# A change to a kernel

A Trainium2 kernel in raw Bass. Each change is traced through the code before it is run; then its result is given, and at the end why.

## The inputs

The reference program's inputs, by name, type and shape:

~~~text
x: float32 [3125, 256]
src: int32 [103125]
dst: int32 [103125]
edge_attr_8: float32 [103125, 8]
edge_weight: float32 [103125]
L0_gnn_Wq: float32 [256, 256]
L0_gnn_Wk: float32 [256, 256]
L0_gnn_Wv: float32 [256, 256]
L0_gnn_Wo: float32 [256, 256]
L0_ffn_router_w1: float32 [256, 128]
L0_ffn_router_b1: float32 [128]
L0_ffn_router_w2: float32 [128, 6]
L0_ffn_router_b2: float32 [6]
L0_ffn_expert_w1: float32 [6, 256, 256]
L0_ffn_expert_b1: float32 [6, 256]
L0_ffn_expert_w2: float32 [6, 256, 256]
L0_ffn_expert_b2: float32 [6, 256]
L0_ffn_expert_w3: float32 [6, 256, 256]
L0_ffn_expert_b3: float32 [6, 256]
L1_gnn_weight: float32 [256, 256]
L1_gnn_attn_l: float32 [4, 64]
L1_gnn_attn_r: float32 [4, 64]
L1_ffn_Wr: float32 [256, 8]
L1_ffn_br: float32 [8]
L1_ffn_W1: float32 [8, 256, 256]
L1_ffn_b1: float32 [8, 256]
L1_ffn_g1: float32 [8, 256]
L1_ffn_be1: float32 [8, 256]
L1_ffn_m1: float32 [8, 256]
L1_ffn_v1: float32 [8, 256]
L1_ffn_W2: float32 [8, 256, 256]
L1_ffn_b2: float32 [8, 256]
L1_ffn_g2: float32 [8, 256]
L1_ffn_be2: float32 [8, 256]
L1_ffn_m2: float32 [8, 256]
L1_ffn_v2: float32 [8, 256]
L1_ffn_Wo: float32 [8, 256, 256]
L1_ffn_bo: float32 [8, 256]
L2_gnn_W: float32 [2, 128, 256]
L2_gnn_b: float32 [2, 128]
L2_gnn_a: float32 [2, 256]
L2_ffn_weight: float32 [256, 256]
L2_ffn_bias: float32 [256]
L3_gnn_W: float32 [256, 256]
L3_gnn_b: float32 [256]
L3_ffn_gamma: float32 [256]
L3_ffn_beta: float32 [256]
L3_ffn_Wr: float32 [256, 8]
L3_ffn_br: float32 [8]
L3_ffn_W1: float32 [8, 256, 512]
L3_ffn_b1: float32 [8, 512]
L3_ffn_W2: float32 [8, 512, 256]
L3_ffn_b2: float32 [8, 256]
~~~

## The kernel

This version passes the check below. Parts that the changes do not touch are left out, as marked.

~~~python
import concourse.bass as bass
from concourse import mybir
from contextlib import ExitStack
fp32 = mybir.dt.float32
i32 = mybir.dt.int32
bf16 = mybir.dt.bfloat16
ALU = mybir.AluOpType
ACT = mybir.ActivationFunctionType
AX = mybir.AxisListType
P = 128
N = 3125
F = 256
E = 103125
TILES = -(-N // P)
NP = TILES * P
# ... lines 16 to 22 left out
    def sb(self, name, shape, dt=fp32):
        return self.ctx.enter_context(self.nc.sbuf_tensor(f"{self.name}_{name}", shape, dt))
    def ps(self, name, shape, dt=fp32):
        return self.ctx.enter_context(self.nc.psum_tensor(f"{self.name}_{name}", shape, dt))
    def sem(self, name):
        self.sems.append(self.nc.alloc_semaphore(f"{self.name}_{name}"))
        return self.sems[-1]
# ... lines 30 to 37 left out
    return bass.IndirectOffsetOnAxis(ap=ap, axis=0)
def projection_phase(nc, name, ident_dram, a_dram, w_drams, out_drams, res_dram=None, bias_dram=None,
# ... lines 40 to 43 left out
    with ExitStack() as ctx:
# ... lines 45 to 83 left out
        def store(sp, g):
            at = 0
            for i, o in enumerate(out_drams):
                sp.dma_start(rows(o, g, GROUP * P), og[:, :, at:at + o.shape[1]]).then_inc(stored[i], 16)
                at += o.shape[1]
        with nc.Block() as block:
# ... lines 90 to 115 left out
            def _(pool):
                pool.memset(epsb[:], EPS).then_inc(eps_set, 1)
                for sem in (xT_ready, product_ready, tile_out):
                    pool.sem_inc(sem, 1)
                if normalize:
                    pool.sem_inc(turned, 1)
                for sem in stored:
                    pool.sem_inc(sem, 16)
# ... lines 124 to 128 left out
            def _(act):
                act.wait_ge(eps_set, 1)
                with act.Fori(0, GROUPS) as g:
# ... lines 132 to 136 left out
                    act.activation(xT[:].rearrange("p t k n -> p (t k n)"), tp[:, 0:2 * GROUP * P],
                                   ACT.Copy).then_inc(xT_ready, 1)
# ... lines 139 to 212 left out
def moe_phase(nc, name, ident_dram, x_dram, out_dram, router, gate, w1, hidden_act, w2, w3, b3, inner_norm=None):
    Ex, _, H = w1.shape
    MB = H // P
# ... lines 216 to 219 left out
    with ExitStack() as ctx:
# ... lines 221 to 255 left out
        before = s.sb("before", [P, Ex, Ex])
# ... lines 257 to 325 left out
        for to, of in by_feature:
            feature_loads += [(to[:, e, :], of[e].rearrange("(m p) -> p m", p=P)) for e in range(Ex)]
        with nc.Block() as block:
            @block.sync
            def _(sp):
                sp.dma_start(x[:], rows(x_dram, 0, GROUP * P)).then_inc(x_loaded, 16)
                for to, of in loads:
                    sp.dma_start(to, of, allow_slow_non_contiguous=True).then_inc(const_loaded, 16)
                for to, of in feature_loads:
                    sp.dma_start(to, of, allow_slow_non_contiguous=True).then_inc(features_loaded, 16)
                for g in range(1, GROUPS):
                    sp.wait_ge(xn_ready, norms * g)
                    sp.dma_start(x[:], rows(x_dram, g, GROUP * P)).then_inc(x_loaded, 16)
                    for to, of in weight_loads[g - 1::GROUPS - 1]:
                        sp.dma_start(to, of).then_inc(weights_loaded, 16)
# ... lines 341 to 351 left out
            def _(pool):
# ... lines 353 to 356 left out
                for sem in (logits_ready, xT_ready, turned, hidden_ready, combined):
                    pool.sem_inc(sem, 1)
                pool.sem_inc(stored, 16)
            @block.scalar
            def _(act):
# ... lines 362 to 391 left out
                with act.Fori(0, GROUPS) as g:
                    j = 0
                    for e in range(Ex):
                        for layer, m_n in enumerate(sizes):
                            to = (h1, h2)[layer]
# ... lines 397 to 478 left out
            def _(dve):
# ... lines 480 to 499 left out
                with dve.Fori(0, GROUPS) as g:
                    dve.wait_ge(x_loaded, 16 * g + 16)
                    dve.wait_ge(turned, g + 1)
                    for i in range(norms):
                        of = x if i == 0 else xn
# ... lines 505 to 560 left out
                with dve.Fori(0, GROUPS) as g:
                    dve.drain()
                    dve.tensor_copy(gates[:], all_gates[:, bass.ds(g * GROUP, GROUP), :]).then_inc(gates_ready, 1)
# ... lines 564 to 585 left out
def sparse_moe_phase(nc, name, ident_dram, before_dram, x_dram, out_dram, sorted_dram, result_dram, router, gate, w1, act_1, b1,
                     w2, b2, w3, b3, inner_norm=None):
    Ex, _, H = w1.shape
    MB = H // P
# ... lines 590 to 592 left out
    BLOCKS = TILES + Ex
# ... lines 594 to 596 left out
    with ExitStack() as ctx:
        s = Scope(nc, ctx, name)
        ident = s.sb("ident", [P, P])
        earlier = s.sb("earlier", [P, P])
# ... lines 601 to 725 left out
        def blocks_of(eng, run):
            for e in range(Ex):
                first = eng.value_load(first_block[0:1, e:e + 1], min_val=0, max_val=BLOCKS - 1)
# ... lines 729 to 733 left out
        with nc.Block() as block:
            @block.sync
            def _(sp):
                sp.dma_start(x[:, tiles_of(0), :], rows(x_dram, 0, GROUP * P)).then_inc(x_loaded[0], 16)
                for to, of in consts:
                    sp.dma_start(to, of, allow_slow_non_contiguous=True).then_inc(const_loaded, 16)
                for g in range(1, GROUPS):
                    sp.dma_start(x[:, tiles_of(g), :], rows(x_dram, g, GROUP * P)).then_inc(x_loaded[g], 16)
                for to, of in weights:
                    sp.dma_start(to, of, allow_slow_non_contiguous=True).then_inc(weights_loaded, 16)
# ... lines 744 to 748 left out
                for e in range(Ex):
                    n = sp.value_load(rows_of[0:1, e:e + 1], min_val=0, max_val=NP)
                    sp.dma_start(sorted_dram[bass.ds(n + e * REGION, PAIR), :].rearrange("(a p) n -> p a n", p=P),
                                 zero[:].rearrange("p (a n) -> p a n", a=1).to_broadcast([P, 2, F])).then_inc(cleared, 16)
# ... lines 753 to 765 left out
            def _(pool):
# ... lines 767 to 772 left out
                pool.sem_inc(xs_turned, 1)
                pool.sem_inc(ys_ready, 1)
                pool.dma_start(primed[:], ident_dram[0:1, :]).then_inc(ys_stored, 16)
                def wait_apart(sem, value):
                    pool.wait_ge(sem, value)
                    pool.sem_inc(pool_waited, 1)
# ... lines 779 to 798 left out
            def _(act):
                act.wait_ge(pool_set, 1)
                act.wait_ge(const_loaded, 16 * len(consts))
                for step in range(GROUPS + 1):
# ... lines 803 to 810 left out
                    if step < GROUPS:
# ... lines 812 to 814 left out
                        act.activation(all_xT[:].rearrange("p k (t n) -> p t k n", n=P),
                                       pX[:, 0:2 * GROUP * P].rearrange("p (t k n) -> p t k n", k=2, n=P),
                                       ACT.Copy).then_inc(xT_ready, 1)
# ... lines 818 to 824 left out
                def run(e, b):
                    for j in range(HID):
                        act.wait_ge(hidden_product, b * HID + (j + 1))
                        if j < MB:
                            to, bias = h1[:, j, :], ha[:, e, j:j + 1]
                        else:
                            to, bias = h2[:, j - MB, :], hb[:, e, j - MB:j - MB + 1]
                        act.activation(to, pA[j][:, 0:PAIR], act_1, bias=bias).then_inc(hidden_ready, 1)
                blocks_of(act, run)
            @block.tensor
            def _(pe):
# ... lines 836 to 880 left out
                def run(e, b):
                    pe.wait_ge(xs_ready, b + 1)
                    for m in range(MB):
                        for k in range(2):
                            last = nc.tensor.matmul(pA[m][:, 0:PAIR], wa[:, e, k, m * P:(m + 1) * P], xT[:, k, :],
                                                    start=(k == 0), stop=(k == 1))
                        last.then_inc(hidden_product, 1)
                    pe.wait_ge(xs_loaded, b * 16 + 32)
                    turn()
                    if deep:
                        pe.wait_ge(hidden_ready, b * HID + MB)
                        for m in range(2):
                            for k in range(2):
                                last = nc.tensor.matmul(pA[MB + m][:, 0:PAIR], wb[:, e, k, m * P:(m + 1) * P], h1[:, k, :],
                                                        start=(k == 0), stop=(k == 1))
                            last.then_inc(hidden_product, 1)
                    pe.wait_ge(hidden_ready, b * HID + HID)
                    pe.wait_ge(ys_ready, b * 2 + 1)
                    for a in range(2):
                        for k in range(KC):
                            last = nc.tensor.matmul(pX[:, (a + 1) * 512:(a + 1) * 512 + F], last_h[:, k, a * P:(a + 1) * P],
                                                    wc[:, e, k, :], start=(k == 0), stop=(k == KC - 1))
                        last.then_inc(out_product, 1)
# ... lines 904 to 909 left out
            def _(dve):
# ... lines 911 to 914 left out
                def norm(g):
                    dve.wait_ge(x_loaded[g], 16)
                    for i in range(norms):
                        of = x if i == 0 else xn
# ... lines 919 to 940 left out
                def choose(g):
                    mine = tiles_of(g)
                    dve.wait_ge(logits_ready, g + 1)
                    dve.tensor_tensor(z[:], pA[2 + g % 2][:, 0:GROUP * Ex].rearrange("p (t e) -> p t e", e=Ex),
                                      rb[:].rearrange("p (a e) -> p a e", a=1).to_broadcast(wide), ALU.add).then_inc(logits_read, 1)
# ... lines 946 to 1072 left out
                def run(e, b):
                    copy_turned(b + 1)
                    for a in range(2):
                        dve.wait_ge(out_product, b * 2 + (a + 1))
                        if a == 0:
                            dve.wait_ge(ys_stored, b * 16 + 16)
                        dve.tensor_tensor(ys[:, a, :], pX[:, (a + 1) * 512:(a + 1) * 512 + F], bc[:, e, :], ALU.add)\
                            .then_inc(ys_ready, 1)
# ... lines 1081 to 1103 left out
def ffn3(nc, a, x, out, by_expert, by_block):
    p = "L3_ffn_"
    sparse_moe_phase(nc, "ffn3", a["ident"], a["before"], x, out, by_expert, by_block, (a[p + "Wr"], a[p + "br"]),
                     "top2_softmax", a[p + "W1"], ACT.Gelu, a[p + "b1"], None, None, a[p + "W2"], a[p + "b2"],
# ... lines 1108 to 1116 left out
def order_phase(nc, name, a, key_dram, order_dram, keys_dram, perm, counts, natural, place, main_bodies):
    BLOCK = 13
    BLOCKS = COLS // BLOCK
    assert BLOCKS * BLOCK == COLS and BLOCKS % 2 == 0
    with ExitStack() as ctx:
# ... lines 1122 to 1130 left out
        before = s.sb("before", [P, P])
# ... lines 1132 to 1156 left out
        hot_ready = [s.sem(f"hot_ready{u}") for u in range(2)]
# ... lines 1158 to 1170 left out
        with nc.Block() as block:
# ... lines 1172 to 1183 left out
            def _(pool):
                pool.iota(iota_low[:], [[1, P]], base=0, channel_multiplier=0, allow_small_or_imprecise_dtypes=True)
                pool.iota(node[:], [[P, ALL_TILES]], base=0, channel_multiplier=1)
# ... lines 1187 to 1190 left out
                for k in range(TILES):
                    if k == 0:
                        pool.wait_ge(record_ready, 1)
                    pool.indirect_dma_start(out=order_dram, in_=record[:, k, :], in_offset=None,
                                            out_offset=bass.IndirectOffsetOnAxis(ap=place[:, k:k + 1], axis=0))\
                        .then_inc(scattered, 16)
                pool.wait_ge(degf_ready, 1)
                pool.partition_all_reduce(most[:], degf[:], P, bass.bass_isa.ReduceOp.max).then_inc(most_ready, 1)
                pool.wait_ge(scattered, 16 * TILES)
            @block.tensor
            def _(pe):
                pe.wait_ge(zero_set, 1)
                for u in range(2):
                    pe.sem_inc(hot_used[u], 1)
                nc.tensor.matmul(p_deg[:, 0:TILES], zero[:], zero[:, 0:TILES], start=True, stop=False)
                with pe.Fori(0, BLOCKS // 2) as i:
                    for u in range(2):
                        pe.wait_ge(hot_ready[u], i + 1)
# ... lines 1209 to 1220 left out
            def _(dve):
# ... lines 1222 to 1232 left out
                with dve.Fori(0, BLOCKS // 2) as i:
                    for u in range(2):
                        dve.wait_ge(hot_used[u], i + 1)
                        at = bass.ds((i * 2 + u) * BLOCK, BLOCK)
                        dve.tensor_tensor(one_low[u][:], iota_low[:].rearrange("p (a n) -> p a n", a=1).to_broadcast([P, BLOCK, P]),
                                          low[:, at].rearrange("p (t a) -> p t a", a=1).to_broadcast([P, BLOCK, P]),
                                          ALU.is_equal)
                        dve.tensor_tensor(one_high[u][:], iota_low[:, 0:TILES].rearrange("p (a n) -> p a n", a=1).to_broadcast([P, BLOCK, TILES]),
                                          high[:, at].rearrange("p (t a) -> p t a", a=1).to_broadcast([P, BLOCK, TILES]),
                                          ALU.is_equal)
                        dve.drain().then_inc(hot_ready[u], 1)
# ... lines 1244 to 1310 left out
ALL_BODIES = TILES * MAIN + 2 * SETS + SETS
def find_edges(nc, s, perm, edges_dram, edges):
# ... lines 1313 to 1317 left out
    def gather(pool):
        pool.iota(slot[:], [[1, SLOTS]], base=0, channel_multiplier=0, allow_small_or_imprecise_dtypes=True)\
# ... lines 1320 to 1323 left out
    def compute(dve):
# ... lines 1325 to 1327 left out
        for g in range(GROUPS):
            mine = slice(g * GROUP, (g + 1) * GROUP)
            dve.tensor_tensor(pen[:], slot[:].rearrange("p (a s) -> p a s", a=1).to_broadcast([P, GROUP, SLOTS]),
                              degree[:, mine].rearrange("p (t a) -> p t a", a=1).to_broadcast([P, GROUP, SLOTS]), ALU.is_ge)
# ... lines 1332 to 1336 left out
            dve.tensor_tensor(bias, bias, pen[:].rearrange("p t (s a) -> p t s a", a=1).to_broadcast([P, GROUP, SLOTS, HEADS]),
# ... lines 1338 to 1340 left out
def attention_phase(nc, name, a, perm, main_bodies, edges, kv_dram, q_dram, state_dram):
    with ExitStack() as ctx:
# ... lines 1343 to 1359 left out
        first = s.sb("first", [P, ALL_BODIES])
# ... lines 1361 to 1387 left out
        with nc.Block() as block:
            @block.sync
            def _(sp):
                sp.dma_start(ident[:], a["ident"]).then_inc(const_loaded, 16)
                sp.wait_ge(plan_ready, 1)
                with sp.Fori(0, group_count(sp)) as g:
                    for k in range(SETS):
                        b = g * SETS + k
                        t = sp.value_load(tile_of[0:1, bass.ds(b, 1)], min_val=0, max_val=TILES)
                        sp.wait_ge(out_ready, b + 3)
                        sp.wait_ge(stored, 16 * b + 32)
                        sp.dma_start(state_dram[bass.ds(t * P, P), :], out[k % 2][:]).then_inc(stored, 16)
                sp.wait_ge(stored, group_count(sp) * (16 * SETS) + 32)
                sp.sem_inc(all_stored, 1)
            @block.gpsimd
            def _(pool):
                pool.iota(number[:], [[1, ALL_BODIES]], base=0, channel_multiplier=0, allow_small_or_imprecise_dtypes=True)
                pool.drain().then_inc(number_set, 1)
                for k in range(SETS):
                    pool.sem_inc(released[k], 1)
                pool.sem_inc(out_ready, 1)
                pool.sem_inc(stored, 32)
# ... lines 1410 to 1412 left out
                def wait_apart(sem, value):
                    pool.wait_ge(sem, value)
                    pool.sem_inc(pool_waited, 1)
# ... lines 1416 to 1424 left out
            def _(act):
                def piece(b):
                    return act.value_load(piece_of[0:1, bass.ds(b, 1)], min_val=0, max_val=TILES * MAIN - 1)
                def find_index(b, k):
                    at = piece(b)
                    act.activation(index[k][:], source[:, bass.ds(at * R, R), 0], ACT.Copy).then_inc(index_ready, 1)
                def stage(b, v):
                    at = piece(b)
                    act.activation(p_q[v][:, 0:F].rearrange("p (a n) -> p a n", a=1), q[:, bass.ds(at // MAIN, 1), :],
                                   ACT.Copy, scale=SCALE)
                    act.activation(prod[v][:, :, :, HD], bias[:, bass.ds(at * R, R), 1:EDGE], ACT.Copy).then_inc(staged, 1)
                def copy_sum(v):
                    act.activation(out[v][:, 0:MSG], p_msg[v][:, 0:MSG], ACT.Copy).then_inc(out_ready, 1)
# ... lines 1438 to 1442 left out
                with act.Fori(0, group_count(act)) as g:
                    for k in range(SETS):
# ... lines 1445 to 1448 left out
                        act.activation(score[1 - v][:, R, :], peak[v][:], ACT.Identity, bias=first[:, bass.ds(b + 1, 1)])
# ... lines 1450 to 1452 left out
                        act.activation(out[v][:, MSG:STATE], peak[v][:], ACT.Copy)
# ... lines 1454 to 1474 left out
            def _(dve):
                def over(ap, shape, pattern, **kw):
                    return ap.rearrange(pattern, **kw).to_broadcast(shape)
                def plan():
# ... lines 1479 to 1499 left out
                    dve.tensor_scalar(first[:], turn[:], 0.0, -BIG, ALU.is_equal, ALU.mult)
# ... lines 1501 to 1533 left out
def overflow_phase(nc, name, perm, counts, edges_dram, kv_dram, q_dram, state_dram):
    with ExitStack() as ctx:
# ... lines 1536 to 1561 left out
        def slots(eng, body):
            total = eng.value_load(counts[0:1, (ALL_TILES - 1) * 2 + EXTRA_BASE:(ALL_TILES - 1) * 2 + EXTRA_BASE + 1],
                                   min_val=0, max_val=E)
            with eng.If(total > 0):
                with eng.Fori(0, TILES) as t:
                    n = eng.value_load(counts[0:1, bass.ds(t * 2 + N_EXTRA, 1)], min_val=0, max_val=E)
                    base = eng.value_load(counts[0:1, bass.ds(t * 2 + EXTRA_BASE, 1)], min_val=0, max_val=E)
                    with eng.If(n > 0):
                        body(t, n, base)
        with nc.Block() as block:
            @block.gpsimd
            def _(pool):
                def tile(t, n, base):
                    pool.wait_ge(record_ready, t + 1)
                    pool.sem_inc(pool_waited, 1)
                    pool.indirect_dma_start(out=own[:], out_offset=None, in_=q_dram,
                                            in_offset=rows_at(record[:, NODE:NODE + 1])).then_inc(own_loaded, 16)
                    pool.dma_start(state[:], state_dram[bass.ds(t * P, P), :]).then_inc(state_loaded, 16)
                    with pool.Fori(0, n * R) as i:
                        at = base * R + i + 1
                        pool.wait_ge(edge_ready, at)
                        pool.sem_inc(pool_waited, 1)
# ... lines 1584 to 1586 left out
                        pool.sem_inc(pool_waited, 1)
# ... lines 1588 to 1590 left out
                    pool.sem_inc(pool_waited, 1)
                    pool.dma_start(state_dram[bass.ds(t * P, P), :], state[:]).then_inc(stored, 16)
# ... lines 1593 to 1604 left out
            def _(dve):
                sums = state[:, 0:MSG].rearrange("p (h d) -> p h d", h=HEADS)
                peak = state[:, MSG:STATE]
                def over(ap, n):
                    return ap.rearrange("p (h a) -> p h a", a=1).to_broadcast([P, HEADS, n])
                def tile(t, n, base):
                    dve.tensor_copy(record[:].rearrange("p (a c) -> p a c", a=1), perm[:, bass.ds(t, 1), :])
# ... lines 1612 to 1655 left out
def own_rows(nc, s, loaded, state_dram, place, natural):
# ... lines 1657 to 1663 left out
    def normalize(dve, g, to, ready):
        dve.tensor_scalar(degree[:], natural[:, :, 1], 0.0, None, ALU.is_gt)
        dve.wait_ge(loaded, 16 * TILES)
        sums = raw[:, bass.ds(g * GROUP, GROUP), 0:MSG].rearrange("p t (h d) -> p t h d", h=HEADS)
        dve.reciprocal(inv[:], sums[:, :, :, HD])
        dve.drain()
        dve.tensor_tensor(inv[:], inv[:], degree[:, bass.ds(g * GROUP, GROUP)].rearrange("p (t a) -> p t a", a=1)
                          .to_broadcast([P, GROUP, HEADS]), ALU.mult)
        dve.drain()
        dve.tensor_tensor(to[:].rearrange("p t (h d) -> p t h d", h=HEADS), sums[:, :, :, 0:HD],
                          inv[:].rearrange("p t (h a) -> p t h a", a=1).to_broadcast([P, GROUP, HEADS, HD]), ALU.mult)
# ... lines 1675 to 1680 left out
def find_slots(nc, s, natural, src_dram, weight_dram, slots):
# ... lines 1682 to 1689 left out
    weight_loaded = s.sem("weight_loaded")
    real = slice(0, TILES)
    def gather(pool):
        pool.iota(slot[:], [[1, SLOTS]], base=0, channel_multiplier=0, allow_small_or_imprecise_dtypes=True)\
            .then_inc(slot_set, 1)
        for to, of, sem in ((source, src_dram, source_loaded), (weight, weight_dram, weight_loaded)):
            for k in range(TILES):
                pool.indirect_dma_start(out=to[:, k, :], out_offset=None, in_=of,
                                        in_offset=bass.IndirectOffsetOnAxis(ap=natural[:, k, 0:1], axis=0))\
                    .then_inc(sem, 16)
    def compute(dve):
        dve.tensor_copy(degf[:], natural[:, :, 1])
        dve.memset(low[:, TILES:SLOT_TILES, :], NOWHERE)
        dve.memset(high[:, TILES:SLOT_TILES, :], 0.0)
        dve.memset(weight[:, TILES:SLOT_TILES, :], 0.0)
        dve.drain()
        dve.wait_ge(slot_set, 1)
        dve.tensor_tensor(valid[:], slot[:].rearrange("p (a s) -> p a s", a=1).to_broadcast([P, TILES, SLOTS]),
                          degf[:].rearrange("p (t a) -> p t a", a=1).to_broadcast([P, TILES, SLOTS]), ALU.is_lt)
        dve.wait_ge(source_loaded, 16 * TILES)
        dve.tensor_scalar(part[:], source[:], P - 1, None, ALU.bitwise_and)
        dve.drain()
        dve.tensor_copy(low[:, real, :], part[:])
        dve.drain()
        dve.tensor_scalar(part[:], source[:], 7, None, ALU.logical_shift_right)
        dve.scalar_tensor_tensor(low[:, real, :], low[:, real, :], -NOWHERE, valid[:], ALU.add, ALU.mult)
        dve.drain()
        dve.tensor_copy(high[:, real, :], part[:])
        dve.tensor_scalar(low[:, real, :], low[:, real, :], NOWHERE, None, ALU.add)
        dve.wait_ge(weight_loaded, 16 * TILES)
        dve.drain()
    return gather, compute, None
def table_phase(nc, name, a, slots, count_rows, weight_slabs):
    CHUNK = 8
    CHUNKS = P // CHUNK
# ... lines 1725 to 1730 stand in the diff
        ident = s.sb("ident", [P, P])
        ident16 = s.sb("ident16", [P, P], bf16)
        iota = s.sb("iota", [P, P])
        picked = s.sb("picked", [P, 3, 2, SLOTS])
# ... lines 1735 to 1744 stand in the diff
        p_turn = [s.ps(f"p_turn{v}", [P, 1024], bf16) for v in range(2)]
        p_slot = s.ps("p_slot", [P, 512])
        const_loaded = s.sem("const_loaded")
        pool_set = s.sem("pool_set")
# ... lines 1749 to 1790 stand in the diff
                dve.wait_ge(pool_set, 1)
                dve.tensor_copy(ident16[:], ident[:])
# ... lines 1793 to 1822 stand in the diff
            @block.tensor
            def _(pe):
                pe.wait_ge(ident_ready, 1)
                def turn_slots(i):
                    pe.wait_ge(slots_picked, i + 1)
                    for j in range(3):
# ... lines 1829 to 1872 stand in the diff
        record = s.sb("record", [P, 4], i32)
        nodef = s.sb("nodef", [P, 1])
        rowf = s.sb("rowf", [P, 1])
        part = s.sb("part", [P, 1], i32)
        slabf = s.sb("slabf", [P, 1])
        lowf = s.sb("lowf", [P, 1])
        edgef = s.sb("edgef", [P, 1])
        endf = s.sb("endf", [P, 1])
        edge = s.sb("edge", [P, 1], i32)
        source = s.sb("source", [P, 1], i32)
        weight = s.sb("weight", [P, 1])
        taken = s.sb("taken", [P, 1])
        cell_count = s.sb("cell_count", [P, 1], i32)
        cell_weight = s.sb("cell_weight", [P, 1], i32)
        edge_ready = s.sem("edge_ready")
        cells_ready = s.sem("cells_ready")
        source_loaded = s.sem("source_loaded")
        weight_loaded = s.sem("weight_loaded")
        count_added = s.sem("count_added")
        weight_added = s.sem("weight_added")
        pool_waited = s.sem("pool_waited")
        def rows_at(ap):
            return bass.IndirectOffsetOnAxis(ap=ap, axis=0)
        def slots(eng, body):
            total = eng.value_load(counts[0:1, (ALL_TILES - 1) * 2 + EXTRA_BASE:(ALL_TILES - 1) * 2 + EXTRA_BASE + 1],
                                   min_val=0, max_val=E)
            with eng.If(total > 0):
                with eng.Fori(0, TILES) as t:
                    n = eng.value_load(counts[0:1, bass.ds(t * 2 + N_EXTRA, 1)], min_val=0, max_val=E)
                    base = eng.value_load(counts[0:1, bass.ds(t * 2 + EXTRA_BASE, 1)], min_val=0, max_val=E)
                    with eng.If(n > 0):
                        body(t, n, base)
            return total
        with nc.Block() as block:
            @block.gpsimd
            def _(pool):
                def tile(t, n, base):
                    with pool.Fori(0, n * R) as i:
                        at = base * R + i + 1
                        pool.wait_ge(edge_ready, at)
                        pool.sem_inc(pool_waited, 1)
# ... lines 1914 to 1918 left out
                        pool.sem_inc(pool_waited, 1)
# ... lines 1920 to 1929 left out
            def _(dve):
                def tile(t, n, base):
                    dve.tensor_copy(record[:].rearrange("p (a c) -> p a c", a=1), perm[:, bass.ds(t, 1), :])
# ... lines 1933 to 1969 left out
def edge_phase(nc, name, rows_dram, cells_of, x_dram, out_dram, numbers_dram):
    HEADS = 2
    HD = F // HEADS
    C = HD + 1
    PER = 512 // C
    PASSES = 3
    BLOCKS = -(-TILES // PASSES)
# ... lines 1977 to 1979 left out
    with ExitStack() as ctx:
# ... lines 1981 to 2015 left out
        def rows_of(dram, b0, b1):
            return dram[b0 * P:b1 * P, :].rearrange("(k p) n -> p k n", p=P)
        with nc.Block() as block:
            @block.sync
            def _(sp):
# ... lines 2021 to 2028 left out
                for n, (b0, b1) in enumerate(passes):
# ... lines 2030 to 2034 left out
                    sp.dma_start(x[:, 0:b1 - b0, :], rows_of(x_dram, b0, b1)).then_inc(x_loaded, 16)
# ... lines 2036 to 2039 left out
            def _(pool):
                pool.memset(zero[:], 0.0)
                pool.drain().then_inc(zero_set, 1)
                for k in range(GROUP):
                    pool.sem_inc(cell_used[k], 1)
                pool.sem_inc(exps_used, 2)
                pool.sem_inc(edge_used, 2)
            @block.scalar
            def _(act):
# ... lines 2049 to 2052 left out
                for n, (b0, b1) in enumerate(passes):
                    w = (b1 - b0) * P
                    with act.Fori(0, GROUPS) as g:
                        for k in range(GROUP):
                            act.wait_ge(cell_used[k], g + (n * GROUPS + 1))
                            act.dma_start(cell[k][:, 0:w], cells_of[bass.ds((g * GROUP + k) * P, P), b0 * P:b1 * P])\
                                .then_inc(cell_loaded[k], 16)
                            for v in range(HEADS):
                                act.wait_ge(exps_used, (g * GROUP + (n * TILES + k)) * HEADS + (v + 1))
                                act.activation(steep[v][:, 0:w], number[:, v, b0 * P:b1 * P], ACT.Exp, scale=-0.8,
                                               bias=minus[:, bass.ds(g * GROUP + k, 1), v]).then_inc(exps_ready, 1)
                    act.wait_ge(low_ready, n + 1)
                    act.activation(low[:, 0:(b1 - b0) * F], low[:, 0:(b1 - b0) * F], ACT.Exp).then_inc(low_exp, 1)
            @block.tensor
            def _(pe):
                pe.wait_ge(zero_set, 1)
                pe.wait_ge(rows_ready, 1)
                for n, (b0, b1) in enumerate(passes):
# ... lines 2071 to 2075 left out
                    with pe.Fori(0, GROUPS) as g:
                        for k in range(GROUP):
                            for v in range(HEADS):
                                pe.wait_ge(edge_ready, (g * GROUP + (n * TILES + k)) * HEADS + (v + 1))
                                of = edge[v]
                                for b in range(b1 - b0):
                                    unit = b * HEADS + v
                                    to = unit // PER * 512 + unit % PER * C
                                    rhs = hs[:, bass.ds(g * GROUP + k, 1), v, :]
                                    last = nc.tensor.matmul(p_sum[:, to:to + C], of[:, b * P:(b + 1) * P],
# ... lines 2086 to 2092 left out
            def _(dve):
# ... lines 2094 to 2098 left out
                dve.tensor_tensor(hs[:, :, :, 0:HD], h[:, :, 0:F].rearrange("p t (h d) -> p t h d", h=HEADS),
                                  fade[:].rearrange("p t (h a) -> p t h a", a=1).to_broadcast([P, TILES, HEADS, HD]), ALU.mult)
                dve.tensor_copy(hs[:, :, :, HD], fade[:])
                dve.drain().then_inc(rows_ready, 1)
                for n, (b0, b1) in enumerate(passes):
                    w = (b1 - b0) * P
                    units = (b1 - b0) * HEADS
# ... lines 2106 to 2118 left out
                    xf = x[:, 0:b1 - b0, :].rearrange("p b d -> p (b d)")
# ... lines 2120 to 2124 left out
                    for u0, u1, of in parts(HD, C):
                        dve.tensor_copy(inv[:, u0:u1].rearrange("p (u a) -> p u a", a=1), of)
                    dve.drain()
                    dve.tensor_scalar(none[:, 0:units], inv[:, 0:units], 0.0, None, ALU.is_equal)
# ... lines 2129 to 2133 left out
                    for u0, u1, of in parts(0, HD):
                        dve.tensor_tensor(value[:, u0:u1, :], of,
                                          inv[:, u0:u1].rearrange("p (u a) -> p u a", a=1).to_broadcast([P, u1 - u0, HD]),
# ... lines 2137 to 2200 left out
def mix_phase(nc, name, src_dram, dst_dram, table, x_dram, out_dram):
# ... lines 2202 to 2204 left out
    with ExitStack() as ctx:
# ... lines 2206 to 2209 left out
        right = s.sb("right", [P, TILES, row])
# ... lines 2211 to 2223 left out
        with nc.Block() as block:
            @block.sync
            def _(sp):
                for to, of in ((left_at, src_dram), (right_at, dst_dram)):
                    sp.dma_start(to[:], of[0:NP, :].rearrange("(k p) a -> p (k a)", p=P),
# ... lines 2229 to 2236 left out
            def _(pool):
                pool.wait_ge(at_loaded, 32)
                for k in range(TILES):
                    for to, at in ((left, left_at), (right, right_at)):
                        pool.indirect_dma_start(out=to[:, k, :], out_offset=None, in_=table,
                                                in_offset=bass.IndirectOffsetOnAxis(ap=at[:, k:k + 1], axis=0))\
                            .then_inc(gathered[k // GROUP], 16)
            @block.scalar
            def _(act):
                for g in range(GROUPS):
                    t = slice(g * GROUP, (g + 1) * GROUP)
# ... lines 2248 to 2250 left out
            def _(dve):
                for g in range(GROUPS):
                    t = slice(g * GROUP, (g + 1) * GROUP)
                    def by_tile(v):
                        return v.rearrange("p (t a) -> p t a", a=1).to_broadcast([P, GROUP, HEADS])
                    dve.wait_ge(gathered[g], 2 * GROUP * 16)
                    dve.tensor_tensor(score[:, t, :], left[:, t, F:F + HEADS], right[:, t, F + HEADS:F + 2 * HEADS], ALU.add)
# ... lines 2258 to 2270 left out
                    dve.tensor_tensor(mixed[:].rearrange("p t (h d) -> p t h d", h=HEADS),
                                      right[:, t, 0:F].rearrange("p t (h d) -> p t h d", h=HEADS),
                                      alpha[:, t, :].rearrange("p t (h a) -> p t h a", a=1).to_broadcast([P, GROUP, HEADS, HD]),
# ... lines 2274 to 2280 left out
                    dve.tensor_tensor(xh, xh, mean[:].rearrange("p t (a d) -> p t a d", a=1).to_broadcast([P, GROUP, HEADS, HD]),
                                      ALU.add).then_inc(out_ready, 1)
def build_program(nc, a, out):
# ... lines 2284 to 2299 left out
    count_rows = count_table.rearrange("(r c) a -> r (c a)", c=NP)
    weight_slabs = weight_table.rearrange("(t p n) a -> t p (n a)", p=P, n=NP)
    with nc.sbuf_tensor("perm", [P, ALL_TILES, 4], i32) as perm, \
# ... lines 2303 to 2315 left out
        with nc.sbuf_tensor("slots", [P, 3, SLOT_TILES, SLOTS], fp32) as slots:
# ... lines 2317 to 2319 left out
            table_phase(nc, "tables", a, slots, count_rows, weight_slabs)
# ... lines 2321 to 2325 left out
        edge_phase(nc, "gnn2", h, count_rows, xs[4], xs[5], numbers)
# ... lines 2327 to 2368 left out
~~~

## The check

Each version is built for the chip and then run in the instruction-level simulator with its race detector on. The run must end, and the outputs must be finite and agree with the reference within bounds. A version can fail by a data race, a semaphore race, a deadlock, NaN or inf, wrong values, a read of memory that it has not written, or a refusal by the build. The simulator fills memory that was never written with NaN and refuses most reads of bytes that still belong to an earlier tile.

## Change 1, to the kernel above

~~~diff
--- before.py
+++ after.py
@@ -1725,6 +1725,7 @@
     PAIRS = TABLE_TILES // 2
     BOTH = 2 * TILES
     HALF = CHUNK // 2
+    AHEAD = 4
     TURNS = -(-BOTH // CHUNK)
     with ExitStack() as ctx:
         s = Scope(nc, ctx, name)
@@ -1735,10 +1736,10 @@
         low_c = s.sb("low_c", [P, P])
         second = s.sb("second", [P, 1])
         high_c = s.sb("high_c", [P, P])
-        w_c = s.sb("w_c", [P, P])
-        hot = [s.sb(f"hot{v}", [P, CHUNK, P]) for v in range(2)]
-        spread = s.sb("spread", [P, P, 2 * BOTH])
-        count_slab = s.sb("count_slab", [P, BOTH, P], bf16)
+        w_c = [s.sb(f"w_c{v}", [P, P]) for v in range(2)]
+        hot = [s.sb(f"hot{b}", [P, CHUNK, P]) for b in range(AHEAD)]
+        right = [s.sb(f"right{b}", [P, CHUNK, 2 * BOTH]) for b in range(AHEAD)]
+        count_slab = [s.sb(f"count_slab{v}", [P, BOTH, P], bf16) for v in range(2)]
         count_row = s.sb("count_row", [P, BOTH * P])
         weight_slab = [s.sb(f"weight_slab{v}", [P, BOTH, P]) for v in range(2)]
         p_pair = [s.ps(f"p_pair{v}", [P, 2, 512]) for v in range(2)]
@@ -1749,42 +1750,61 @@
         ident_ready = s.sem("ident_ready")
         slots_picked = s.sem("slots_picked")
         slots_turned = s.sem("slots_turned")
-        spread_ready = s.sem("spread_ready")
+        slots_read = s.sem("slots_read")
         hot_ready = s.sem("hot_ready")
+        right_ready = s.sem("right_ready")
         pairs_summed = s.sem("pairs_summed")
         pairs_read = s.sem("pairs_read")
         row_turned = s.sem("row_turned")
         row_read = s.sem("row_read")
         row_stored = s.sem("row_stored")
         slab_stored = s.sem("slab_stored")
+        assert PAIRS % 2 == 1
         def all_pairs(eng, run):
+            run(0, 0, True)
             with eng.Fori(0, PAIRS // 2) as two:
-                for v in range(2):
-                    run(two * 2 + v, v)
-            if PAIRS % 2:
-                run(PAIRS - 1, 0)
+                run(two * 2 + 1, 1, False)
+                run(two * 2 + 2, 0, False)
+        def across_tiles(v, n, m):
+            return v.rearrange("p (n a) -> p n a", a=1).to_broadcast([P, n, m])
+        def counting(n, m):
+            return iota[:, 0:m].rearrange("p (a m) -> p a m", a=1).to_broadcast([P, n, m])
         with nc.Block() as block:
             @block.sync
             def _(sp):
                 sp.dma_start(ident[:], a["ident"]).then_inc(const_loaded, 16)
-                def store(i, v):
+                def store_rows(j):
+                    sp.wait_ge(row_read, j * TURNS + (TURNS + 1))
+                    sp.dma_start(count_rows[bass.ds(j * (2 * P), 2 * P), :].rearrange("(t p) n -> p t n", p=P),
+                                 count_row[:].rearrange("p (t n) -> p t n", t=2)).then_inc(row_stored, 16)
+                def store(i, v, first):
+                    if not first:
+                        store_rows(i - 1)
                     sp.wait_ge(pairs_read, i * CHUNKS + (CHUNKS + 2))
                     sp.dma_start(weight_slabs[bass.ds(i * 2, 2), :, :].rearrange("t p n -> p t n"),
                                  weight_slab[v][:].rearrange("p (t h) n -> p t (h n)", t=2)).then_inc(slab_stored, 16)
-                    sp.wait_ge(row_read, i * TURNS + (TURNS + 1))
-                    sp.dma_start(count_rows[bass.ds(i * (2 * P), 2 * P), :].rearrange("(t p) n -> p t n", p=P),
-                                 count_row[:].rearrange("p (t n) -> p t n", t=2)).then_inc(row_stored, 16)
                 all_pairs(sp, store)
+                store_rows(PAIRS - 1)
                 sp.wait_ge(slab_stored, 16 * PAIRS + 32)
                 sp.wait_ge(row_stored, 16 * PAIRS + 16)
             @block.gpsimd
             def _(pool):
                 pool.iota(iota[:], [[1, P]], base=0, channel_multiplier=0, allow_small_or_imprecise_dtypes=True)
                 pool.drain().then_inc(pool_set, 1)
-                pool.sem_inc(pairs_summed, 2)
+                pool.sem_inc(pairs_summed, AHEAD)
                 pool.sem_inc(row_read, 1)
                 pool.sem_inc(row_stored, 16)
                 pool.sem_inc(slab_stored, 32)
+                pool.sem_inc(right_ready, CHUNKS + 1)
+                def build_right(i, v, first):
+                    for c in range(CHUNKS):
+                        at = slice(c * CHUNK, (c + 1) * CHUNK)
+                        to = right[c % AHEAD]
+                        pool.wait_ge(hot_ready, i * CHUNKS + (c + 1))
+                        pool.tensor_tensor(to[:, :, BOTH:2 * BOTH], to[:, :, 0:BOTH],
+                                           across_tiles(w_c[v][:, at], CHUNK, BOTH), ALU.mult)
+                        pool.drain().then_inc(right_ready, 1)
+                all_pairs(pool, build_right)
             @block.vector
             def _(dve):
                 dve.wait_ge(const_loaded, 16)
@@ -1793,30 +1813,23 @@
                 dve.memset(second[0:P // 2, :], 0.0)
                 dve.memset(second[P // 2:P, :], float(TILES))
                 dve.drain().then_inc(ident_ready, 1)
-                def across_tiles(v, n, m):
-                    return v.rearrange("p (n a) -> p n a", a=1).to_broadcast([P, n, m])
-                def counting(n, m):
-                    return iota[:, 0:m].rearrange("p (a m) -> p a m", a=1).to_broadcast([P, n, m])
                 def pick(i):
                     dve.tensor_copy(picked[:], slots[:, :, bass.ds(i * 2, 2), :]).then_inc(slots_picked, 1)
-                def build(i, v):
+                def build(i, v, first):
                     dve.wait_ge(slots_turned, i + 1)
                     pick(i + 1)
                     dve.tensor_copy(low_c[:], p_slot[:, 0:P])
                     dve.tensor_scalar(high_c[:], p_slot[:, P:2 * P], second[:, 0:1], None, ALU.add)
-                    dve.tensor_copy(w_c[:], p_slot[:, 2 * P:3 * P])
-                    dve.drain()
-                    dve.wait_ge(pairs_summed, i * CHUNKS + 2)
-                    dve.tensor_tensor(spread[:, :, 0:BOTH], across_tiles(high_c[:], P, BOTH), counting(P, BOTH),
-                                      ALU.is_equal)
-                    dve.drain()
-                    dve.tensor_tensor(spread[:, :, BOTH:2 * BOTH], spread[:, :, 0:BOTH], across_tiles(w_c[:], P, BOTH),
-                                      ALU.mult)
-                    dve.drain().then_inc(spread_ready, 1)
+                    dve.wait_ge(right_ready, i * CHUNKS + 1)
+                    dve.tensor_copy(w_c[v][:], p_slot[:, 2 * P:3 * P])
+                    dve.drain().then_inc(slots_read, 1)
                     for c in range(CHUNKS):
+                        at = slice(c * CHUNK, (c + 1) * CHUNK)
                         dve.wait_ge(pairs_summed, i * CHUNKS + (c + 1))
-                        dve.tensor_tensor(hot[c % 2][:], across_tiles(low_c[:, c * CHUNK:(c + 1) * CHUNK], CHUNK, P),
-                                          counting(CHUNK, P), ALU.is_equal).then_inc(hot_ready, 1)
+                        dve.tensor_tensor(right[c % AHEAD][:, :, 0:BOTH], across_tiles(high_c[:, at], CHUNK, BOTH),
+                                          counting(CHUNK, BOTH), ALU.is_equal)
+                        dve.tensor_tensor(hot[c % AHEAD][:], across_tiles(low_c[:, at], CHUNK, P), counting(CHUNK, P), ALU.is_equal)
+                        dve.drain().then_inc(hot_ready, 1)
                     dve.drain()
                 pick(0)
                 all_pairs(dve, build)
@@ -1829,44 +1842,54 @@
                         last = nc.tensor.transpose(p_slot[:, j * P:(j + 1) * P],
                                                    picked[:, j].rearrange("p t s -> p (t s)"), ident[:])
                     last.then_inc(slots_turned, 1)
-                def sum_pairs(i, v):
-                    pe.wait_ge(spread_ready, i + 1)
+                def turn_rows(j, v, t):
+                    pe.wait_ge(pairs_read, j * CHUNKS + (CHUNKS + 2))
+                    pe.wait_ge(row_read, j * TURNS + max(t, 1))
+                    for b in range(t * CHUNK, min(t * CHUNK + CHUNK, BOTH)):
+                        last = nc.tensor.transpose(p_turn[t % 2][:, b % CHUNK * P:(b % CHUNK + 1) * P],
+                                                   count_slab[v][:, b, :], ident16[:])
+                    last.then_inc(row_turned, 1)
+                def sum_pairs(i, v, first):
+                    pe.wait_ge(slots_read, i + 1)
                     turn_slots(i + 1)
                     for c in range(CHUNKS):
                         pe.wait_ge(hot_ready, i * CHUNKS + (c + 1))
+                        pe.wait_ge(right_ready, i * CHUNKS + (c + CHUNKS + 2))
                         pe.wait_ge(pairs_read, i * CHUNKS + (c + 1))
                         for r in range(CHUNK):
                             at = p_pair[c % 2][:, r // HALF, r % HALF * 2 * BOTH:(r % HALF + 1) * 2 * BOTH]
-                            last = nc.tensor.matmul(at, hot[c % 2][:, r, :], spread[:, c * CHUNK + r, :], start=True, stop=True)
+                            last = nc.tensor.matmul(at, hot[c % AHEAD][:, r, :], right[c % AHEAD][:, r, :], start=True, stop=True)
                         last.then_inc(pairs_summed, 1)
-                    pe.wait_ge(pairs_read, i * CHUNKS + (CHUNKS + 2))
-                    for t in range(TURNS):
-                        pe.wait_ge(row_read, i * TURNS + max(t, 1))
-                        for b in range(t * CHUNK, min(t * CHUNK + CHUNK, BOTH)):
-                            last = nc.tensor.transpose(p_turn[t % 2][:, b % CHUNK * P:(b % CHUNK + 1) * P],
-                                                       count_slab[:, b, :], ident16[:])
-                        last.then_inc(row_turned, 1)
+                        if not first and c % 2 == 1 and c // 2 < TURNS:
+                            turn_rows(i - 1, 1 - v, c // 2)
                 turn_slots(0)
                 all_pairs(pe, sum_pairs)
+                for t in range(TURNS):
+                    turn_rows(PAIRS - 1, 0, t)
             @block.scalar
             def _(act):
-                def read(i, v):
+                def read_rows(j, t):
+                    if t == 0:
+                        act.wait_ge(row_stored, j * 16 + 16)
+                    act.wait_ge(row_turned, j * TURNS + (t + 1))
+                    b0, b1 = t * CHUNK, min(t * CHUNK + CHUNK, BOTH)
+                    act.activation(count_row[:, b0 * P:b1 * P], p_turn[t % 2][:, 0:(b1 - b0) * P], ACT.Copy)\
+                        .then_inc(row_read, 1)
+                def read(i, v, first):
                     act.wait_ge(slab_stored, i * 16 + 16)
                     for c in range(CHUNKS):
-                        act.wait_ge(pairs_summed, i * CHUNKS + (c + 3))
+                        act.wait_ge(pairs_summed, i * CHUNKS + (c + (AHEAD + 1)))
                         at = slice(c * CHUNK, (c + 1) * CHUNK)
                         of = p_pair[c % 2][:, :, 0:HALF * 2 * BOTH].rearrange("p b (r n) -> p n b r", r=HALF)
-                        act.activation(count_slab[:, :, at].rearrange("p n (b r) -> p n b r", b=2), of[:, 0:BOTH], ACT.Copy)
+                        act.activation(count_slab[v][:, :, at].rearrange("p n (b r) -> p n b r", b=2), of[:, 0:BOTH], ACT.Copy)
                         act.activation(weight_slab[v][:, :, at].rearrange("p n (b r) -> p n b r", b=2),
                                        of[:, BOTH:2 * BOTH], ACT.Copy).then_inc(pairs_read, 1)
-                    act.wait_ge(row_stored, i * 16 + 16)
-                    for t in range(TURNS):
-                        act.wait_ge(row_turned, i * TURNS + (t + 1))
-                        b0, b1 = t * CHUNK, min(t * CHUNK + CHUNK, BOTH)
-                        act.activation(count_row[:, b0 * P:b1 * P], p_turn[t % 2][:, 0:(b1 - b0) * P], ACT.Copy)\
-                            .then_inc(row_read, 1)
+                        if not first and c % 2 == 0 and 1 <= c // 2 <= TURNS:
+                            read_rows(i - 1, c // 2 - 1)
                 act.sem_inc(pairs_read, 2)
                 all_pairs(act, read)
+                for t in range(TURNS):
+                    read_rows(PAIRS - 1, t)
 def spill_phase(nc, name, perm, counts, src_dram, weight_dram, count_table, weight_table):
     with ExitStack() as ctx:
         s = Scope(nc, ctx, name)
~~~

### Trace

1. Hunks in order.
 - `AHEAD = 4` is new.
 - `w_c` becomes two buffers and `hot` four. `spread` gives way to four `right` buffers of [P, 8, 100], and `count_slab` becomes two.
 - `spread_ready` goes; `slots_read` and `right_ready` arrive.
 - `all_pairs` runs pair 0 statically, then odd/even pairs in the loop, and passes `first`.
 - SP stores rows one pair late.
 - Pool gains `build_right`, and its starting increments change.
 - DVE builds `right` by chunk.
 - PE and ACT interleave the row turns of pair i-1 with the chunks of pair i.

2. Constants. TILES=25, BOTH=50, CHUNK=8, CHUNKS=16, HALF=4, TURNS=7. TABLE_TILES is not printed. An odd PAIRS is asserted; 26 tiles would give 13. The new loop makes 1 + 2*(PAIRS//2) calls, which is PAIRS when odd. Parities: pair 0 v=0, `two * 2 + 1` v=1, `two * 2 + 2` v=0, so the last pair has v=0. SBUF shrinks: `spread` gave back 51200 bytes, while `right` adds 12800, `hot` 8192, `count_slab` 12800 and `w_c` 512. PSUM is unchanged at four `p_pair` banks, two `p_turn` and one `p_slot`.

3. Does `pairs_summed` protect four-deep buffers? Let G = 16i + c. Pool gives 4 and PE one per chunk. DVE waits for G+1, which needs chunk G-4 finished. G=0..3 pass on the 4; G=4 needs 5, so chunk 0; G=207 needs 208, so chunk 203. Both `hot[c % AHEAD]` and the first half of `right` are therefore free of PE reads. ACT waits `c + (AHEAD + 1)`, G+5, exactly chunk G's own increment.

4. The second half of `right` is written by Pool after `pool.wait_ge(hot_ready, i * CHUNKS + (c + 1))`. DVE emits that from a drain placed after both writes, and DVE had already seen chunk G-4 consumed. So the read of `to[:, :, 0:BOTH]` sees new data and the write follows the old matmuls. Could DVE overwrite the first half while Pool still reads it for G-4? PE waited for Pool's G-4 before raising `pairs_summed`, so no.

5. `right_ready` counts. Pool starts it at 17 and chunk G brings it to G+18. PE waits `i * CHUNKS + (c + CHUNKS + 2)`, G+18: 18 at the start, 225 at the last chunk of 13 pairs. DVE waits `i * CHUNKS + 1` before `w_c[v]`. For i=2 that is 33 = 17+16, pair 0 finished in Pool; for i=0 and 1 the 17 suffices and the buffers are fresh. All increments come from one engine in one stream.

6. Is the Pool instruction legal? All operands are fp32 in SBUF, shape [P, 8, 50], with a zero-step last dimension on `w_c`. GpSimd has no PSUM route, and `w_c[v]` is an SBUF copy of `p_slot`, made by DVE. The GPSIMD page of the Trainium skill warns that consecutive Pool instructions do not hold the eight cores together. Here each core reads its own partitions, written by DVE, and `pool.drain()` carries the completion increment. Whether a register-valued wait directly before a Pool tensor instruction builds is not shown; `wait_apart` is printed elsewhere with only part of its use.

7. `p_slot` and `picked`. DVE copies `low_c`, `high_c` and `w_c[v]`, then `dve.drain().then_inc(slots_read, 1)`. PE waits `slots_read` i+1 before `turn_slots(i + 1)`, so the bank is not rewritten during a read. `pick(i + 1)` follows `slots_turned` i+1. The chunk builds read `low_c` and `high_c` after the drain, and the closing drain of `build` protects them from the next pair.

8. `pairs_read` starts at 2. Chunk G writes `p_pair[c % 2]` after G+1, meaning chunk G-2 was read. ACT reads one pair of banks while PE fills the other, so no bank conflict.

9. Row turns on PE: c=1,3,...,13 give t=0..6. For i=1, v=1, the call uses `count_slab[0]`, pair 0's slab; for i=2 it uses slab 1. The wait `j * CHUNKS + (CHUNKS + 2)` is 18 for j=0, all sixteen chunks read. The trailing calls use slab 0, matching the last pair. Bank reuse: `row_read` reaches 7j+t once turn t-2 is copied, and PE waits 7j+max(t,1). At t=0 the value 7j+1 means turn 6 of j-1 was copied; t=1 uses the other bank, last used by turn 5.

10. Can the interleave lock? ACT reads rows at c=2,4,...,14, t=0..6, each after PE's turn at c=2t+1. PE's turn t=2 at c=5 waits for ACT's row 0, done after ACT's c=2, which of PE needs only chunk 2 and the turn at c=1. At the end, turn 6 at c=13 waits 7j+6, row 4, done at ACT c=10; PE's chunk 10 came earlier. No cycle forms.

11. Is `count_slab[v]` overwritten too early? ACT refills slab 0 in pair 2; its turns happened in pair 1, and ACT's `row_turned` wait for t=6 there precedes pair 2. The count write comes before the weight write carrying `pairs_read`, and ScalarE is strict FIFO; the copies are similar in size. The skill does not give an explicit completion order for that pair, so some doubt remains.

12. Stores. SP issues slab 0, rows 0, slab 1, rows 1, the same sequence as before. `store_rows(j)` waits 7j+8, the starting 1 plus all rows of j, reached in ACT's pair j+1 at c=14. ACT waits `row_stored` 16j+16 before refilling `count_row`, so rows j-1 have landed and only one row DMA is outstanding.

13. `slab_stored`: ACT's wait at pair i is 16i+16, meaning slab i-2. Could slab i-1's increments help meet it? SP may issue it once `pairs_read` is 16i+2, so two DMAs can share this semaphore in flight. The DMA page warns that partial counts can then mix. The old wait, starting value and DMA order are identical, and the diff adds no new overlap kind; but this is a residual hazard, not a closed point. A slab DMA has a full pair of chunks before its successor.

14. Starting increments. Pool adds `right_ready` last, after `pairs_summed`, `row_read`, `row_stored` and `slab_stored`. PE's first `pairs_summed` increment follows `right_ready` 18, so every engine increment on those counters, SP's DMAs included, comes after Pool's.

15. Indices. `i - 1` has smallest loop value 0 and largest PAIRS-2. `pick(PAIRS)` existed before. The last turn covers b=48 and 49, 256 columns, matching ACT's slice. Values agree: one-hot in columns 0:50, the weighted copy in 50:100, same matmul shape.

16. Weighing. No wait is off by one and no cycle appears. The riskiest new access is Pool's in-place second half of `right`, closed by PE's `right_ready` wait at G+18 and DVE's wait at G+1. Remaining doubt lies with the unseen builder rules and the shared `slab_stored` count. The forecast is a pass.

Verdict before the run: it passes the check (chance of passing: 86 in 100).

### Result

The version failed with a semaphore race.

~~~text
SemaphoreRace: SP (I-5110) increments semaphore 113:tables_slab_stored from 48 to 64 and is not ordered after Activation (I-6811)'s wait for it >= 48, which can be met by SP (I-5077) (incremented it to 48) and also by this update: on hardware the wait may pass after either.
~~~

## Trying a fix

Step 13 found this. I-5077 is slab 0's increment, 32 to 48; I-5110 is slab 1's, 48 to 64. ACT's pair 2 wait for 48 needs slab 0, yet slab 1 can supply the count. A repair must count each `weight_slab` buffer on its own semaphore.

~~~diff
--- before.py
+++ after.py
@@ -1759,5 +1759,5 @@
         row_read = s.sem("row_read")
         row_stored = s.sem("row_stored")
-        slab_stored = s.sem("slab_stored")
+        slab_stored = [s.sem(f"slab_stored{v}") for v in range(2)]
         assert PAIRS % 2 == 1
         def all_pairs(eng, run):
@@ -1783,8 +1783,9 @@
                     sp.wait_ge(pairs_read, i * CHUNKS + (CHUNKS + 2))
                     sp.dma_start(weight_slabs[bass.ds(i * 2, 2), :, :].rearrange("t p n -> p t n"),
-                                 weight_slab[v][:].rearrange("p (t h) n -> p t (h n)", t=2)).then_inc(slab_stored, 16)
+                                 weight_slab[v][:].rearrange("p (t h) n -> p t (h n)", t=2)).then_inc(slab_stored[v], 16)
                 all_pairs(sp, store)
                 store_rows(PAIRS - 1)
-                sp.wait_ge(slab_stored, 16 * PAIRS + 32)
+                for v in range(2):
+                    sp.wait_ge(slab_stored[v], 16 * (PAIRS // 2 + 2 - v))
                 sp.wait_ge(row_stored, 16 * PAIRS + 16)
             @block.gpsimd
@@ -1795,5 +1796,6 @@
                 pool.sem_inc(row_read, 1)
                 pool.sem_inc(row_stored, 16)
-                pool.sem_inc(slab_stored, 32)
+                for v in range(2):
+                    pool.sem_inc(slab_stored[v], 16)
                 pool.sem_inc(right_ready, CHUNKS + 1)
                 def build_right(i, v, first):
@@ -1877,5 +1879,5 @@
                         .then_inc(row_read, 1)
                 def read(i, v, first):
-                    act.wait_ge(slab_stored, i * 16 + 16)
+                    act.wait_ge(slab_stored[v], i * 8 + (16 - 8 * v))
                     for c in range(CHUNKS):
                         act.wait_ge(pairs_summed, i * CHUNKS + (c + (AHEAD + 1)))
~~~

Each semaphore starts at 16. ACT's pair i waits for 8i+16 on buffer 0 or 8i+8 on buffer 1, exactly slab i-2. Slab i increments that semaphore only after ACT's `pairs_read` of pair i, hence after the wait. For 13 pairs the final counts are 128 and 112. One more semaphore is used. `row_stored` has one DMA outstanding and stays ordered. A fault elsewhere, hidden by the early stop, is the main risk; a pass is likely. Chance of passing: 88 in 100.

The patched version passed the check.

The run confirms that two semaphores remove the reported race and that no second fault stops the check; the patched version was not run on a chip. The patch cures the fault for one more semaphore and gives up no overlap. "A repair must count each `weight_slab` buffer on its own semaphore" is too strong: SP waiting for slab i-1's count before issuing slab i would also order the increments, at the cost of overlap.

## Why change 1 failed

Unless the waiting engine already knows that the increments its wait counted have landed, a DMA's increment that the wait did not count must be ordered after the wait or after the increments it counted; the DMA page of the Trainium skill asks for one semaphore per in-flight slot. Before, ACT had waited in pair 1 for rows 0, issued after slab 0. That the checker took slab 0's increment as landed by then is inferred; no message here shows why the earlier version passed. On a chip mixed counts could let ACT overwrite `weight_slab[0]` during its store, in a narrow window (not run).

The trace in hindsight. Step 13 went wrong. It found that slab i-1's DMA may be issued before ACT's wait, then set this aside because "The old wait, starting value and DMA order are identical, and the diff adds no new overlap kind". It assumed that identical lines keep identical protection, and did not follow the moved `row_stored` wait.

The removed `act.wait_ge(row_stored, i * 16 + 16)` gave 32 in pair 1. The new `act.wait_ge(row_stored, j * 16 + 16)` with j=0 gives 16. Setting these two beside ACT's slab wait in pair 2 would have shown that ACT no longer waits for rows 0 before it. Step 12 stated the new wait's value but only asked whether `count_row` was safe.

"A slab DMA has a full pair of chunks before its successor" is a timing argument and orders nothing. Step 16 named the shared count as a doubt, yet ranked Pool's write as the riskiest access and forecast a pass. The patched version passed with Pool's write left as it was.

To carry over. When a change delays a wait on one DMA semaphore by a loop trip, recheck the waits on other semaphores that followed it. For buffers sharing one completion count, ask whether the next buffer's DMA can be issued before the wait for the earlier one; if it can, its increment must be ordered after the increments which that wait counts, or the waiting engine must already know that those have landed.
